# A change to a kernel

A Trainium2 kernel in Tile for eight cores. Each change is traced through the code before it is run; then its result is given, and at the end why.

## The inputs

From the reference program:

~~~python
kernel_name = 'mk_flamingo_gated_d1_seqx_r4_1c551d'
~~~

The reference program's inputs, by name, type and shape, before any split over the cores:

~~~text
x: bfloat16 [32, 128, 256]
ctx_768: bfloat16 [32, 128, 192]
g_xattn: bfloat16 [1]
g_ffn: bfloat16 [1]
L0_xattn_Wq: bfloat16 [256, 1024]
L0_xattn_Wk: bfloat16 [192, 1024]
L0_xattn_Wv: bfloat16 [192, 1024]
L0_xattn_Wo: bfloat16 [1024, 256]
L0_xattn_bo: bfloat16 [256]
L0_ffn_gate_w: bfloat16 [8, 256]
L0_ffn_fc1_w: bfloat16 [8, 1024, 256]
L0_ffn_fc1_b: bfloat16 [8, 1, 1024]
L0_ffn_fc2_w: bfloat16 [8, 1024, 256]
L0_ffn_fc2_b: bfloat16 [8, 1, 256]
~~~

## The kernel

This version passes the check below.

~~~python
import concourse.bass as bass
import concourse.tile as tile
from concourse import mybir
from concourse.replica_groups import get_cc_xor_peer_info
from contextlib import ExitStack
BF = mybir.dt.bfloat16
F32 = mybir.dt.float32
U32 = mybir.dt.uint32
ACT = mybir.ActivationFunctionType
ALU = mybir.AluOpType
AX = mybir.AxisListType
CORES = ("core_a", "core_b", "hbm")
GROUP = [list(range(8))]
def input_shard_spec():
    return {
        "x": (CORES, None, None),
        "ctx_768": (CORES, None, None),
        "L0_ffn_fc1_w": (CORES, None, None),
        "L0_ffn_fc1_b": (CORES, None, None),
        "L0_ffn_fc2_w": (CORES, None, None),
        "L0_ffn_fc2_b": (CORES, None, None),
    }
def kernel(tc, ins, outs):
    nc = tc.nc
    x, ctx = ins["x"], ins["ctx_768"]
    out = outs[0]
    pid = nc.vector.partition_id()
    with ExitStack() as st_:
        cst = st_.enter_context(tc.sbuf_pool(name="cst", bufs=1))
        wk = st_.enter_context(tc.sbuf_pool(name="wk", bufs=3))
        ps = st_.enter_context(tc.psum_pool(name="ps", bufs=1))
        dr = st_.enter_context(tc.tile_pool(name="dr", bufs=1, space=bass.MemoryType.DRAM))
        BUFS = {"s": 2, "st": 2, "o": 2, "tp": 1, "mm": 1}
        def pt(shape, dt, tag):
            return ps.tile(shape, dt, tag=tag, bufs=BUFS[tag], name=tag)
        every = [cst.tile([128, 8, 256], BF, name=f"every{b}") for b in range(4)]
        xd = dr.tile([4096, 256], BF, name="xd")
        yd = dr.tile([8192, 256], BF, name="yd")
        Ea = cst.tile([128, 8, 32], U32, name="Ea")
        st_.enter_context(tc.manual_schedule())
        xinc = []
        yinc = []
        xs = cst.tile([128, 4, 256], BF, name="xs")
        nc.sync.dma_start(out=xs[:], in_=x.rearrange("b p d -> p b d"))
        cs = cst.tile([128, 4, 256], BF, name="cs")
        nc.sync.dma_start(out=cs[:, :, 0:192], in_=ctx.rearrange("b p d -> p b d"))
        wk1 = cst.tile([128, 1024], BF, name="wk1")
        nc.sync.dma_start(out=wk1[:], in_=ins["L0_xattn_Wk"][0:128, :])
        wk2 = cst.tile([128, 2, 256], BF, name="wk2")
        for o in range(2):
            nc.sync.dma_start(out=wk2[o * 64:o * 64 + 64], in_=ins["L0_xattn_Wk"][128:192, :].rearrange("p (a o n) -> o p a n", a=2, o=2)[o])
        wq = cst.tile([128, 2, 1024], BF, name="wq")
        nc.sync.dma_start(out=wq[:], in_=ins["L0_xattn_Wq"].rearrange("(k p) n -> p k n", p=128))
        wv1 = cst.tile([128, 1024], BF, name="wv1")
        nc.sync.dma_start(out=wv1[:], in_=ins["L0_xattn_Wv"][0:128, :])
        wv2 = cst.tile([128, 512], BF, name="wv2")
        for o in range(2):
            nc.sync.dma_start(out=wv2[o * 64:o * 64 + 64], in_=ins["L0_xattn_Wv"][128:192, o * 512:o * 512 + 512])
        gx = cst.tile([128, 2], BF, name="gx")
        nc.sync.dma_start(out=gx[:, 0:1], in_=ins["g_xattn"][None, :].to_broadcast([128, 1]))
        nc.sync.dma_start(out=gx[:, 1:2], in_=ins["g_ffn"][None, :].to_broadcast([128, 1]))
        bo = cst.tile([128, 256], BF, name="bo")
        nc.sync.dma_start(out=bo[:], in_=ins["L0_xattn_bo"][None, :].to_broadcast([128, 256]))
        wo = cst.tile([128, 8, 256], BF, name="wo")
        nc.sync.dma_start(out=wo[:], in_=ins["L0_xattn_Wo"].rearrange("(k p) n -> p k n", p=128))
        gw = cst.tile([8, 256], BF, name="gw")
        nc.sync.dma_start(out=gw[:], in_=ins["L0_ffn_gate_w"][:, :])
        f1 = cst.tile([128, 8, 256], BF, name="f1")
        nc.sync.dma_start(out=f1[:], in_=ins["L0_ffn_fc1_w"][0].rearrange("(k p) d -> p k d", p=128))
        b1r = cst.tile([8, 128], BF, name="b1r")
        nc.sync.dma_start(out=b1r[:], in_=ins["L0_ffn_fc1_b"].rearrange("e o (j p) -> (e o j) p", p=128))
        b2 = cst.tile([128, 256], BF, name="b2")
        nc.sync.dma_start(out=b2[:], in_=ins["L0_ffn_fc2_b"].rearrange("e o d -> (e o) d").to_broadcast([128, 256]))
        w2 = cst.tile([128, 8, 256], BF, name="w2")
        nc.sync.dma_start(out=w2[:], in_=ins["L0_ffn_fc2_w"][0].rearrange("(k p) d -> p k d", p=128))
        ones = cst.tile([128, 512], BF, name="ones")
        nc.vector.memset(ones[:], 1.0)
        io = cst.tile([128, 128], F32, name="io")
        nc.gpsimd.iota(io[:], pattern=[[1, 128]], base=0, channel_multiplier=0, allow_small_or_imprecise_dtypes=True)
        ip = cst.tile([128, 1], F32, name="ip")
        nc.gpsimd.iota(ip[:], pattern=[[0, 1]], base=0, channel_multiplier=1, allow_small_or_imprecise_dtypes=True)
        ident = cst.tile([128, 128], BF, name="ident")
        nc.vector.tensor_scalar(ident[:], io[:], ip[:], None, op0=ALU.is_equal)
        ipm = cst.tile([128, 1], F32, name="ipm")
        sel = cst.tile([128, 8, 128], BF, name="sel")
        ltri = cst.tile([128, 128], BF, name="ltri")
        ltro = cst.tile([128, 128], BF, name="ltro")
        io128 = cst.tile([128, 8], F32, name="io128")
        iob = cst.tile([128, 128], BF, name="iob")
        iw = cst.tile([128, 8, 128], BF, name="iw")
        pidf = cst.tile([128, 1], F32, name="pidf")
        before = cst.tile([128, 8], F32, name="before")
        nc.vector.tensor_scalar(ipm[:], ip[:], 64.0, -64.0, op0=ALU.is_ge, op1=ALU.mult)
        nc.vector.tensor_tensor(ipm[:], ipm[:], ip[:], op=ALU.add)
        nc.vector.tensor_tensor(sel[:], io[:, 0:8, None].to_broadcast([128, 8, 128]), ipm[:, :, None].to_broadcast([128, 8, 128]), op=ALU.is_equal)
        nc.vector.tensor_scalar(ltri[:], io[:], ip[:], None, op0=ALU.is_gt)
        nc.vector.tensor_scalar(ltro[:], io[:], ip[:], 1.0, op0=ALU.is_gt, op1=ALU.subtract)
        nc.vector.scalar_tensor_tensor(ltro[:], ident[:], -8191.0, ltro[:], op0=ALU.mult, op1=ALU.add)
        mhalf = cst.tile([128, 4], F32, name="mhalf")
        nc.gpsimd.memset(mhalf[:], -0.5)
        dump = cst.tile([128, 4], F32, name="dump")
        nc.gpsimd.memset(dump[:], 1.0)
        nc.gpsimd.tensor_tensor(dump[:], dump[:], mhalf[:], op=ALU.pow)
        va = cst.tile([128, 4, 16, 65], BF, name="va")
        nmb = [[cst.tile([128, 128], BF, name=f"nm{i}{h}") for h in range(2)] for i in range(2)]
        for i in range(2):
            for h in range(2):
                nc.gpsimd.memset(nmb[i][h][:], 0.0)
        nc.gpsimd.memset(va[:, :, :, 64:65], 1.0)
        rkk = cst.tile([128, 16], F32, name="rkk")
        nc.gpsimd.memset(rkk[:, 0:8], 1.0)
        nc.gpsimd.memset(rkk[:, 8:16], 0.0)
        dume = cst.tile([128, 1], F32, name="dume")
        nc.scalar.activation(dume[:], ones[:, 0:1], ACT.Exp)
        def warm(n):
            for _ in range(n):
                p = pt([128, 512], F32, "o")
                nc.tensor.matmul(p[:], lhsT=ones[:, 0:128], rhs=ones[:], start=True, stop=True)
        warm(7)
        cT = cst.tile([128, 2, 512], BF, name="cT")
        xT = cst.tile([128, 2, 512], BF, name="xT")
        xn = cst.tile([128, 4, 256], BF, name="xn")
        nc.scalar.copy(cs[:, :, 192:256], cs[:, :, 128:192])
        for b in range(4):
            p = pt([128, 2, 128], BF, "s" if b % 2 else "st")
            for k in range(2):
                nc.tensor.transpose(p[:, k], cs[:, b, k * 128:(k + 1) * 128], ident[:])
            nc.scalar.copy(cT[:, :, b * 128:(b + 1) * 128], p[:])
        warm(2)
        stt = cst.tile([128, 4, 6], F32, name="stt")
        ag = cst.tile([128, 4, 2], F32, name="ag")
        rs = cst.tile([128, 4], F32, name="rs")
        for i in range(5):
            if i < 4:
                nc.vector.bn_stats(stt[:, i], xs[:, i])
            if i > 0:
                nc.vector.bn_aggr(ag[:, i - 1], stt[:, i - 1])
        nc.vector.tensor_scalar(rs[:], ag[:, :, 1], 1e-5, None, op0=ALU.add)
        nc.gpsimd.tensor_tensor(rs[:], rs[:], mhalf[:], op=ALU.pow)
        for b in range(4):
            nc.gpsimd.memset(every[b][:], 0.0)
        nc.gpsimd.tensor_scalar(iob[:], io[:], 1.0, None, op0=ALU.mult)
        nc.gpsimd.tensor_scalar(io128[:], io[:, 0:8], 128.0, None, op0=ALU.mult)
        qT = cst.tile([128, 8, 512], BF, name="qT")
        kT = cst.tile([128, 8, 512], BF, name="kT")
        x2 = cst.tile([128, 4, 256], F32, name="x2")
        xf = cst.tile([128, 4, 256], BF, name="xf")
        xc = cst.tile([128, 4, 256], BF, name="xc")
        r2 = cst.tile([128, 4], F32, name="r2")
        xb = cst.tile([128, 4, 256], F32, name="xb")
        tg = cst.tile([128, 2], F32, name="tg")
        tbo = cst.tile([128, 256], F32, name="tbo")
        mx = cst.tile([128, 4, 8], F32, name="mx")
        ix = cst.tile([128, 4, 8], U32, name="ix")
        def KPROJ(a, tags, act):
            ms = [4 * a + 2 * o + i for i in range(2) for o in range(2)]
            ps_ = [pt([128, 512], F32, t) for t in tags]
            for m, p in zip(ms, ps_):
                nc.tensor.matmul(p[:], lhsT=wk1[:, m * 128:(m + 1) * 128], rhs=cT[:, 0], start=True, stop=False)
            for n, p in enumerate(ps_):
                i, o = n // 2, n % 2
                nc.tensor.matmul(p[:], lhsT=wk2[o * 64:o * 64 + 64, a, i * 128:(i + 1) * 128], rhs=cT[o * 64:o * 64 + 64, 1], start=False, stop=True)
            for m, p, ac in zip(ms, ps_, act):
                (nc.scalar.copy if ac else nc.vector.tensor_copy)(kT[:, m], p[:])
        def QPROJ(m, act, tag):
            p = pt([128, 512], F32, tag)
            for k in range(2):
                nc.tensor.matmul(p[:], lhsT=wq[:, k, m * 128:(m + 1) * 128], rhs=xT[:, k], start=k == 0, stop=k == 1)
            if act:
                nc.scalar.activation(qT[:, m], p[:], ACT.Copy, scale=0.125)
            else:
                nc.vector.tensor_scalar(qT[:, m], p[:], 0.125, None, op0=ALU.mult)
        def VPROJ(b, act, tags, ns=(0, 1)):
            ps_ = [pt([128, 512], F32, t) for t in tags]
            for n, p in zip(ns, ps_):
                nc.tensor.matmul(p[:], lhsT=cT[:, 0, b * 128:(b + 1) * 128], rhs=wv1[:, n * 512:(n + 1) * 512], start=True, stop=False)
            for n, p in zip(ns, ps_):
                nc.tensor.matmul(p[:], lhsT=cT[n * 64:n * 64 + 64, 1, b * 128:(b + 1) * 128], rhs=wv2[n * 64:n * 64 + 64], start=False, stop=True)
            for n, p in zip(ns, ps_):
                (nc.scalar.copy if act[n] else nc.vector.tensor_copy)(va[:, b, n * 8:(n + 1) * 8, 0:64], p[:].rearrange("p (h d) -> p h d", d=64))
        KPROJ(0, ("s", "s", "st", "st"), (True, True, True, True))
        for b in range(4):
            nc.vector.tensor_scalar(xn[:, b], xs[:, b], ag[:, b, 0:1], rs[:, b:b + 1], op0=ALU.subtract, op1=ALU.mult)
        for b in range(4):
            p = pt([128, 2, 128], BF, "o")
            for k in range(2):
                nc.tensor.transpose(p[:, k], xn[:, b, k * 128:(k + 1) * 128], ident[:])
            nc.vector.tensor_copy(xT[:, :, b * 128:(b + 1) * 128], p[:])
        for m in range(4):
            QPROJ(m, m % 2 == 1, ("tp", "mm", "o", "o")[m])
        state = {}
        def hk(t, b, g, i):
            o, c0 = (g % 2) * 64, 4 * (g // 2)
            return t[o:o + 64, c0 + i, b * 128:(b + 1) * 128]
        def S(b, h):
            pair = [pt([128, 4, 128], F32, "s") for _ in range(2)]
            for i in range(4):
                for j in range(2):
                    nc.tensor.matmul(pair[j][:, i], lhsT=hk(qT, b, 2 * h + j, i), rhs=hk(kT, b, 2 * h + j, i), start=True, stop=True)
            for j in range(2):
                c = j * 64 + 4 * h
                nc.vector.tensor_reduce(nmb[b % 2][h][:, c:c + 4], pair[j][:], axis=AX.X, op=ALU.max, negate=True)
        def NT(b, h):
            p = pt([128, 128], BF, "mm")
            nc.tensor.transpose(p[:], nmb[b % 2][h][:], ident[:])
            ngm = wk.tile([128, 128], BF, name="ngm", bufs=4)
            nc.scalar.copy(ngm[:], p[:])
            state["ngm", b, h] = ngm
        def ST(b, h):
            pair = [pt([128, 4, 128], F32, "st") for _ in range(2)]
            ngm = state["ngm", b, h]
            for i in range(4):
                for j in range(2):
                    nc.tensor.matmul(pair[j][:, i], lhsT=sel[j * 64:j * 64 + 64, 4 * h + i], rhs=ngm[j * 64:j * 64 + 64], start=True, stop=False)
                for j in range(2):
                    nc.tensor.matmul(pair[j][:, i], lhsT=hk(kT, b, 2 * h + j, i), rhs=hk(qT, b, 2 * h + j, i), start=False, stop=True)
            for j in range(2):
                pr = wk.tile([128, 4, 128], BF, name="pr", bufs=4)
                nc.scalar.activation(pr[:], pair[j][:], ACT.Exp)
                state["pr", b, 2 * h + j] = pr
        def PV(b, h):
            if h == 0:
                state["on", b] = wk.tile([128, 16, 64], BF, name="on", bufs=3)
            on = state["on", b]
            pair, rc = [], []
            for j in range(2):
                pr = state["pr", b, 2 * h + j]
                p = pt([128, 4, 65], F32, "o")
                for i in range(4):
                    nc.tensor.matmul(p[:, i], lhsT=pr[:, i], rhs=va[:, b, 8 * h + 2 * i + j], start=True, stop=True)
                pair.append(p)
            for j in range(2):
                r = wk.tile([128, 4, 1], F32, name="rc", bufs=4)
                nc.vector.reciprocal(r[:], pair[j][:, :, 64:65])
                rc.append(r)
            for j in range(2):
                nc.vector.tensor_tensor(on[:].rearrange('p (m o) d -> p m o d', o=2)[:, 4 * h:4 * h + 4, j], pair[j][:, :, 0:64], rc[j][:].to_broadcast([128, 4, 64]), op=ALU.mult)
        def OT(b, h, tag="tp", act=True):
            onf = state["on", b][:].rearrange("p h d -> p (h d)")
            p = pt([128, 4, 128], BF, tag)
            for k in range(4):
                nc.tensor.transpose(p[:, k], onf[:, (4 * h + k) * 128:(4 * h + k + 1) * 128], ident[:])
            oT = wk.tile([128, 4, 128], BF, name="oT", bufs=8)
            (nc.scalar.copy if act else nc.vector.tensor_copy)(oT[:], p[:])
            state["oT", b, h] = oT
        def WO(b):
            p = pt([128, 256], F32, "s")
            for k in range(8):
                nc.tensor.matmul(p[:], lhsT=state["oT", b, k // 4][:, k % 4], rhs=wo[:, k], start=k == 0, stop=k == 7)
            nc.vector.scalar_tensor_tensor(x2[:, b], p[:], tg[:, 0:1], xb[:, b], op0=ALU.mult, op1=ALU.add)
        def LN1(b):
            st2 = wk.tile([128, 6], F32, name="st2")
            nc.vector.bn_stats(st2[:], x2[:, b])
            state["st2", b] = st2
        def LN2(b):
            ag2 = wk.tile([128, 2], F32, name="ag2", bufs=4)
            nc.vector.bn_aggr(ag2[:], state["st2", b][:])
            nc.vector.tensor_scalar(xc[:, b], x2[:, b], ag2[:, 0:1], None, op0=ALU.subtract)
            state["ag2", b] = ag2
        def R2(b):
            ag2 = state["ag2", b]
            nc.vector.tensor_scalar(r2[:, b:b + 1], ag2[:, 1:2], 1e-5, None, op0=ALU.add)
            nc.gpsimd.tensor_tensor(r2[:, b:b + 1], r2[:, b:b + 1], mhalf[:, 0:1], op=ALU.pow)
            nr = wk.tile([128, 1], F32, name="nr", bufs=4)
            nc.gpsimd.tensor_tensor(nr[:], ag2[:, 0:1], r2[:, b:b + 1], op=ALU.mult)
            nc.gpsimd.tensor_scalar(nr[:], nr[:], -1.0, None, op0=ALU.mult)
            state["nr", b] = nr
        def XF(b):
            nc.scalar.activation(xf[:, b], x2[:, b], ACT.Identity, scale=r2[:, b:b + 1], bias=state["nr", b][:])
        def SEND(b):
            xinc.append(cc.remote_dma_broadcast_einops(xd[:].rearrange("(r b p) d -> b r p d", r=8, b=4)[b], xf[:, b], remote_sem=sx, repeat="R p f -> S R p f", exact_deps=True))
        def RTa(b, tag):
            p = pt([128, 2, 128], BF, tag)
            for k in range(2):
                nc.tensor.transpose(p[:, k], xc[:, b, k * 128:(k + 1) * 128], ident[:])
            xfT = wk.tile([128, 2, 128], BF, name="xfT", bufs=2)
            nc.scalar.copy(xfT[:], p[:])
            state["xfT", b] = xfT
        def RTb(b, tag):
            xfT = state["xfT", b]
            lg = pt([128, 8], F32, tag)
            for k in range(2):
                nc.tensor.matmul(lg[:], lhsT=xfT[:, k], rhs=gT[:, k], start=k == 0, stop=k == 1)
            nc.vector.max(mx[:, b], lg[:])
            nc.vector.max_index(ix[:, b], mx[:, b], lg[:])
        cc = st_.enter_context(tc.collective(replica_groups=GROUP, shared_outs=[xd[:], yd[:], Ea[:]] + [t[:] for t in every], sems=8))
        sx, se, sy, sz = cc.sems[0:4]
        sv = cc.sems[4:8]
        gT = cst.tile([128, 2, 8], BF, name="gT")
        w1 = cst.tile([128, 2, 8, 128], BF, name="w1")
        b1T = cst.tile([128, 8], F32, name="b1T")
        def W1(k, act):
            p = pt([128, 2, 2, 128], BF, "s" if k % 4 else "st")
            for i in range(2):
                for d in range(2):
                    nc.tensor.transpose(p[:, d, i], f1[:, k + i, d * 128:(d + 1) * 128], ident[:])
            (nc.scalar.copy if act else nc.vector.tensor_copy)(w1[:, :, k:k + 2], p[:])
        def TINY():
            p = pt([128, 2, 8], BF, "tp")
            for k in range(2):
                nc.tensor.transpose(p[:, k], gw[:, k * 128:(k + 1) * 128], ident[0:8, 0:8])
            nc.scalar.copy(gT[:], p[:])
            p = pt([128, 8], BF, "tp")
            nc.tensor.transpose(p[:], b1r[:], ident[0:8, 0:8])
            nc.scalar.copy(b1T[:], p[:])
        KPROJ(1, ("st", "st", "tp", "mm"), (True, True, False, True))
        S(0, 0)
        for m in range(4, 8):
            QPROJ(m, m != 5, ("o", "o", "st", "st")[m - 4])
        NT(0, 0)
        VPROJ(0, (True, True), ("o", "o"))
        S(0, 1)
        VPROJ(1, (True, True), ("o", "o"))
        nc.scalar.activation(tg[:], gx[:], ACT.Tanh)
        nc.gpsimd.tensor_scalar(tbo[:], bo[:], tg[:, 0:1], None, op0=ALU.mult)
        for b in range(4):
            nc.gpsimd.tensor_tensor(xb[:, b], xs[:, b], tbo[:], op=ALU.add)
        nc.gpsimd.tensor_copy(iw[:], iob[:, None, :].to_broadcast([128, 8, 128]))
        for t in range(8):
            ST(t // 2, t % 2)
            if t == 7:
                OT(2, 0, act=False)
            if t >= 1:
                PV((t - 1) // 2, (t - 1) % 2)
            if t + 1 < 8:
                NT((t + 1) // 2, (t + 1) % 2)
            if t == 0:
                VPROJ(2, (True, True), ("o", "o"))
                VPROJ(3, (True, True), ("tp",), (0,))
            if t == 1:
                VPROJ(3, (True, True), ("tp",), (1,))
            if 2 <= t < 6:
                OT((t - 2) // 2, t % 2)
            if t + 2 < 8:
                S((t + 2) // 2, t % 2)
            if t == 2:
                nc.vector.tensor_copy(before[:], rkk[:, bass.ds(8 - pid, 8)])
                nc.vector.tensor_copy(pidf[:], io[:, bass.ds(pid, 1)])
        WO(0)
        OT(2, 1, "mm", act=False)
        LN1(0)
        WO(1)
        LN2(0)
        PV(3, 1)
        R2(0)
        OT(3, 0)
        LN1(1)
        LN2(1)
        TINY()
        RTa(0, "st")
        XF(0)
        SEND(0)
        WO(2)
        OT(3, 1, "mm")
        RTb(0, "st")
        RTa(1, "st")
        R2(1)
        LN1(2)
        LN2(2)
        XF(1)
        SEND(1)
        WO(3)
        RTb(1, "st")
        LN1(3)
        LN2(3)
        RTa(2, "st")
        RTb(2, "st")
        R2(2)
        XF(2)
        SEND(2)
        RTa(3, "st")
        RTb(3, "st")
        R2(3)
        inc = cc.remote_dma_broadcast_einops(Ea[:], ix[:].rearrange("p b j -> p (b j)"), remote_sem=se, repeat="R p f -> S p R f")
        XF(3)
        SEND(3)
        cc.wait_inc(sx, sum(xinc), acquire=[xd[:]])
        E = ix[:, :, 0:2]
        cc.wait_inc(se, inc, acquire=[Ea[:]])
        Ev = Ea[:].rearrange("p r (b j) -> p r b j", j=8)[:, :, :, 0:2]
        M = cst.tile([128, 4, 2, 8], BF, name="M")
        nc.vector.tensor_tensor(M[:], E[:, :, :, None].to_broadcast([128, 4, 2, 8]), io[:, None, None, 0:8].to_broadcast([128, 4, 2, 8]), op=ALU.is_equal)
        df = cst.tile([128, 4], F32, name="df")
        nc.vector.tensor_tensor(df[:], mx[:, :, 1], mx[:, :, 0], op=ALU.subtract)
        nc.vector.tensor_tensor(df[:], df[:], r2[:], op=ALU.mult)
        ee = cst.tile([128, 4], F32, name="ee")
        nc.scalar.activation(ee[:], df[:], ACT.Exp)
        dn = cst.tile([128, 4], F32, name="dn")
        nc.vector.tensor_scalar(dn[:], ee[:], 1.0, None, op0=ALU.add)
        nc.vector.reciprocal(dn[:], dn[:])
        nc.vector.tensor_scalar(dn[:], dn[:], tg[:, 1:2], None, op0=ALU.mult)
        nc.vector.tensor_tensor(ee[:], dn[:], ee[:], op=ALU.mult)
        mk = cst.tile([128, 2, 8, 4], BF, name="mk")
        nc.vector.tensor_scalar(mk[:], Ev.rearrange("p r b j -> p j r b"), pidf[:], None, op0=ALU.is_equal)
        mkf = mk[:].rearrange("p j r b -> p (j r b)")
        pB = pt([128, 64], F32, "s")
        nc.tensor.matmul(pB[:], lhsT=ones[:, 0:128], rhs=mkf, start=True, stop=True)
        pA = pt([128, 64], F32, "st")
        nc.tensor.matmul(pA[:], lhsT=ltro[:], rhs=mkf, start=True, stop=True)
        far = cst.tile([128, 64], F32, name="far")
        scn = cst.tile([128, 64], F32, name="scn")
        nc.vector.tensor_tensor_scan(scn[:], ones[:, 0:64], pB[:], 8191.0, ALU.mult, ALU.add)
        nc.vector.tensor_tensor(far[:], pA[:], scn[:], op=ALU.add)
        lmu = cst.tile([128, 32], U32, name="lmu")
        nc.vector.tensor_tensor(lmu[:], far[:, 0:32], far[:, 32:64], op=ALU.min)
        lpu = cst.tile([128, 32], U32, name="lpu")
        nc.vector.tensor_scalar(lpu[:], lmu[:], 127, None, op0=ALU.bitwise_and)
        pw = cst.tile([128, 4, 8, 128], BF, name="pw")
        for q in (1, 3, 0, 2):
            (nc.gpsimd.tensor_copy if q == 2 else nc.scalar.copy)(pw[:, q], lpu[:, q * 8:q * 8 + 8, None].to_broadcast([128, 8, 128]))
        lm = cst.tile([128, 32], F32, name="lm")
        nc.vector.tensor_tensor(lm[:], lmu[:], lpu[:], op=ALU.subtract)
        B = cst.tile([128, 32, 2, 8], BF, name="B")
        Bq = cst.tile([128, 32, 8], F32, name="Bq")
        nc.vector.tensor_tensor(Bq[:], lm[:, :, None].to_broadcast([128, 32, 8]), io128[:, None, :].to_broadcast([128, 32, 8]), op=ALU.is_equal)
        nc.vector.tensor_scalar(B[:, :, 1], Bq[:], ip[:], None, op0=ALU.mult)
        nc.vector.tensor_tensor(B[:, :, 0], Bq[:], io[:, 0:32, None].to_broadcast([128, 32, 8]), op=ALU.mult)
        A = cst.tile([128, 32, 128], BF, name="A")
        pI = pt([128, 2, 8], F32, "mm")
        for q in (1, 2, 3, 0):
            nc.vector.tensor_tensor(A[:, q * 8:(q + 1) * 8], iw[:], pw[:, q], op=ALU.is_equal)
            for t in range(q * 8, q * 8 + 8):
                nc.tensor.matmul(pI[:].rearrange("p a b -> p (a b)"), lhsT=A[:, t], rhs=B[:, t].rearrange("p a b -> p (a b)"), start=t == 8, stop=t == 7)
            if q in (1, 2):
                W1(2 * q - 2, True)
                warm(1)
        idf = cst.tile([128, 16], F32, name="idf")
        nc.vector.tensor_copy(idf[:], pI[:].rearrange("p a b -> p (a b)"))
        idx = cst.tile([128, 8], U32, name="idx")
        nc.vector.scalar_tensor_tensor(idx[:], idf[:, 0:8], 128.0, idf[:, 8:16], op0=ALU.mult, op1=ALU.add)
        gt = cst.tile([128, 8, 256], BF, name="gt")
        for j in range(8):
            nc.gpsimd.indirect_dma_start(out=gt[:, j], out_offset=None, in_=xd[:], in_offset=bass.IndirectOffsetOnAxis(ap=idx[:, j:j + 1], axis=0), bounds_check=4095, oob_is_err=False)
        W1(4, True)
        W1(6, True)
        Ma = cst.tile([128, 8, 4, 2, 8], BF, name="Ma")
        for r in range(8):
            nc.vector.tensor_tensor(Ma[:, r], Ev[:, r, :, :, None].to_broadcast([128, 4, 2, 8]), io[:, None, None, 0:8].to_broadcast([128, 4, 2, 8]), op=ALU.is_equal)
        warm(3)
        pc = pt([128, 512], F32, "mm")
        nc.tensor.matmul(pc[:], lhsT=ones[:, 0:128], rhs=Ma[:].rearrange("p r b j e -> p (r b j e)"), start=True, stop=True)
        call = cst.tile([128, 8, 16], F32, name="call")
        nc.vector.tensor_reduce(call[:].rearrange("p r f -> p (r f)").rearrange("p (r j e) -> p r j e", r=8, j=2), pc[:].rearrange("p (r b j e) -> p r j e b", r=8, b=4, j=2), axis=AX.X, op=ALU.add)
        base = cst.tile([128, 16], F32, name="base")
        tmp = cst.tile([128, 16, 8], F32, name="tmp")
        nc.vector.tensor_tensor(tmp[:], call[:].rearrange("p r f -> p f r"), before[:, None, :].to_broadcast([128, 16, 8]), op=ALU.mult)
        nc.vector.tensor_reduce(base[:], tmp[:], axis=AX.X, op=ALU.add)
        tot = cst.tile([128, 8], F32, name="tot")
        nc.vector.tensor_reduce(tot[:], call[:, :, 0:8].rearrange("p r f -> p f r"), axis=AX.X, op=ALU.add)
        nc.vector.tensor_tensor(base[:, 8:16], base[:, 8:16], tot[:], op=ALU.add)
        pp = pt([128, 4, 16], F32, "mm")
        for b in range(4):
            for c in range(b):
                nc.tensor.matmul(pp[:, b], lhsT=ones[:, 0:128], rhs=M[:, c].rearrange("p j e -> p (j e)"), start=c == 0, stop=False)
            nc.tensor.matmul(pp[:, b], lhsT=ltri[:], rhs=M[:, b].rearrange("p j e -> p (j e)"), start=b == 0, stop=True)
        warm(4)
        lo = cst.tile([128, 8, 8], F32, name="lo")
        lof = lo[:].rearrange("p (b j) e -> p b (j e)", b=4)
        nc.vector.tensor_tensor(lof, pp[:], base[:, None, :].to_broadcast([128, 4, 16]), op=ALU.add)
        nc.vector.tensor_tensor(lo[:], lo[:], M[:].rearrange("p b j e -> p (b j) e"), op=ALU.mult)
        ol = cst.tile([128, 8], F32, name="ol")
        nc.vector.tensor_reduce(ol[:], lo[:], axis=AX.X, op=ALU.add)
        ok = cst.tile([128, 4, 2], F32, name="ok")
        okf = ok[:].rearrange("p b j -> p (b j)")
        nc.vector.tensor_scalar(okf, ol[:], 1024.0, None, op0=ALU.is_lt)
        olu = cst.tile([128, 8], U32, name="olu")
        nc.vector.tensor_scalar(olu[:], ol[:], 1023.0, None, op0=ALU.min)
        olp = cst.tile([128, 8], U32, name="olp")
        nc.vector.tensor_scalar(olp[:], olu[:], 127, None, op0=ALU.bitwise_and)
        e128 = cst.tile([128, 8], F32, name="e128")
        nc.vector.tensor_scalar(e128[:].rearrange("p (b j) -> p b j", j=2), E, 128.0, None, op0=ALU.mult)
        nc.vector.scalar_tensor_tensor(e128[:], olp[:], -7.0, e128[:], op0=ALU.mult, op1=ALU.add)
        row = cst.tile([128, 8], U32, name="row")
        nc.vector.scalar_tensor_tensor(row[:], olu[:], 8.0, e128[:], op0=ALU.mult, op1=ALU.add)
        tmx = cst.tile([128, 1], F32, name="tmx")
        nc.vector.tensor_reduce(tmx[:], tot[:], axis=AX.X, op=ALU.max)
        late = cst.tile([128, 1], U32, name="late")
        nc.vector.tensor_scalar(late[:], tmx[:], 768.0, None, op0=ALU.is_gt)
        nc.vector.tensor_tensor(ok[:, :, 0], ok[:, :, 0], dn[:], op=ALU.mult)
        nc.vector.tensor_tensor(ok[:, :, 1], ok[:, :, 1], ee[:], op=ALU.mult)
        BLOCKS = [(0, 1), (1, 2), (3, 2), (5, 2), (7, 1)]
        def DT(i):
            c0, n = BLOCKS[i]
            p = pt([128, 2, n, 128], BF, "tp")
            for c in range(n):
                for d in range(2):
                    nc.tensor.transpose(p[:, d, c], gt[:, c0 + c, d * 128:(d + 1) * 128], ident[:])
            dT = wk.tile([128, 2, 256], BF, name="dT", bufs=2)
            nc.scalar.copy(dT[:, :, 0:n * 128], p[:].rearrange("p d c t -> p d (c t)"))
            return dT
        yg = [[cst.tile([128, 256], BF, name=f"yg{b}{j}") for j in range(2)] for b in range(4)]
        def GATHER(b, j, n):
            nc.gpsimd.indirect_dma_start(out=yg[b][j][:], out_offset=None, in_=yd[0:n, :], in_offset=bass.IndirectOffsetOnAxis(ap=row[:, 2 * b + j:2 * b + j + 1], axis=0), bounds_check=n - 1, oob_is_err=False)
        ydv = yd[:].rearrange("(c r p) d -> c r p d", r=8, c=8)
        dT = DT(0)
        for i, (c0, n) in enumerate(BLOCKS):
            w = n * 128
            hT = wk.tile([128, 8, 256], BF, name="hT", bufs=2)
            for m in range(0, 8, 2):
                p = pt([128, 2, 256], F32, "s" if m % 4 else "st")
                for j in range(2):
                    for d in range(2):
                        nc.tensor.matmul(p[:, j, 0:w], lhsT=w1[:, d, m + j], rhs=dT[:, d, 0:w], start=d == 0, stop=d == 1)
                nc.scalar.activation(hT[:, m, 0:w], p[:, 0, 0:w], ACT.Relu, bias=b1T[:, m:m + 1])
                nc.vector.tensor_scalar(hT[:, m + 1, 0:w], p[:, 1, 0:w], b1T[:, m + 1:m + 2], 0.0, op0=ALU.add, op1=ALU.max)
            if i + 1 < len(BLOCKS):
                dT = DT(i + 1)
            for c in range(n):
                p = pt([128, 256], F32, "o")
                y = wk.tile([128, 256], BF, name="y", bufs=4)
                if c0 + c == 7:
                    cc.wait_inc(sy, sum(yinc[:6]), acquire=[yd[0:6144, :]])
                    for b in range(4):
                        GATHER(b, 0, 6144)
                for m in range(8):
                    nc.tensor.matmul(p[:], lhsT=hT[:, m, c * 128:(c + 1) * 128], rhs=w2[:, m], start=m == 0, stop=m == 7)
                nc.vector.tensor_tensor(y[:], p[:], b2[:], op=ALU.add)
                yinc.append(cc.remote_dma_broadcast_einops(ydv[c0 + c], y[:], remote_sem=sy if c0 + c < 6 else sz, repeat="R p f -> S R p f", exact_deps=True))
        cc.wait_inc(sz, sum(yinc[6:]), acquire=[yd[6144:8192, :]])
        flag = nc.values_load(late[0:1, 0:1], engines=[mybir.EngineType.Pool], min_val=0, max_val=1)
        with tc.If(flag != 0):
            for b in range(4):
                GATHER(b, 0, 8192)
        fins = []
        for b in range(4):
            GATHER(b, 1, 8192)
        for b in range(4):
            fin = wk.tile([128, 256], BF, name="fin", bufs=4)
            nc.vector.scalar_tensor_tensor(x2[:, b], yg[b][0][:], ok[:, b, 0:1], x2[:, b], op0=ALU.mult, op1=ALU.add)
            fins.append(fin)
        for b in range(4):
            nc.vector.scalar_tensor_tensor(fins[b][:], yg[b][1][:], ok[:, b, 1:2], x2[:, b], op0=ALU.mult, op1=ALU.add)
        for b in range(4):
            for arm in tc.SwitchCoreId([mybir.EngineType.Pool, mybir.EngineType.SP], n=128):
                r = arm.logical % 8
                if r:
                    peer = get_cc_xor_peer_info(arm.logical, r, node_id_4=arm.node_id_4)
                    cc.remote_dma(every[b][:, r], fins[b][:], remote_sem=sv[b], pid=peer.peer_pid, routing_id=peer.peer_routing_id, dma_engine_mask=peer.peer_dma_mask)
                else:
                    inc = sum(bin(get_cc_xor_peer_info(arm.logical ^ q, q, node_id_4=arm.node_id_4).peer_dma_mask).count("1") for q in range(1, 8))
                    cc.wait_inc(sv[b], inc, acquire=[every[b][:]])
                    ob = out.rearrange("(r b) p d -> b p r d", b=4)[b]
                    nc.sync.dma_start(out=ob[:, 0], in_=fins[b][:])
                    nc.sync.dma_start(out=ob[:, 1:8], in_=every[b][:, 1:8])
~~~

## The check

Each version is built for the chip and then run in the instruction-level simulator with its race detector on. The run must end, and the outputs must be finite and agree with the reference within bounds. A version can fail by a data race, a semaphore race, a deadlock, NaN or inf, wrong values, a read of memory that it has not written, or a refusal by the build. The simulator fills memory that was never written with NaN and refuses most reads of bytes that still belong to an earlier tile. Tile gives a tile its slot at its first write; tiles of one tag take their slots in the order in which the code first writes them, while other ready work may be reordered; a deadlock over slots is found when the kernel is built.

## Change 1, to the kernel above

~~~diff
--- before.py
+++ after.py
@@ -243,11 +243,14 @@
             oT = wk.tile([128, 4, 128], BF, name="oT", bufs=8)
             (nc.scalar.copy if act else nc.vector.tensor_copy)(oT[:], p[:])
             state["oT", b, h] = oT
-        def WO(b):
-            p = pt([128, 256], F32, "s")
-            for k in range(8):
-                nc.tensor.matmul(p[:], lhsT=state["oT", b, k // 4][:, k % 4], rhs=wo[:, k], start=k == 0, stop=k == 7)
-            nc.vector.scalar_tensor_tensor(x2[:, b], p[:], tg[:, 0:1], xb[:, b], op0=ALU.mult, op1=ALU.add)
+        def WOh(b, h):
+            if h == 0:
+                state["wo", b] = pt([128, 256], F32, "s")
+            p = state["wo", b]
+            for k in range(4):
+                nc.tensor.matmul(p[:], lhsT=state["oT", b, h][:, k], rhs=wo[:, 4 * h + k], start=h + k == 0, stop=4 * h + k == 7)
+            if h == 1:
+                nc.vector.scalar_tensor_tensor(x2[:, b], p[:], tg[:, 0:1], xb[:, b], op0=ALU.mult, op1=ALU.add)
         def LN1(b):
             st2 = wk.tile([128, 6], F32, name="st2")
             nc.vector.bn_stats(st2[:], x2[:, b])
@@ -308,13 +311,7 @@
         for m in range(4, 8):
             QPROJ(m, m != 5, ("o", "o", "st", "st")[m - 4])
         NT(0, 0)
-        VPROJ(0, (True, True), ("o", "o"))
         S(0, 1)
-        VPROJ(1, (True, True), ("o", "o"))
-        nc.scalar.activation(tg[:], gx[:], ACT.Tanh)
-        nc.gpsimd.tensor_scalar(tbo[:], bo[:], tg[:, 0:1], None, op0=ALU.mult)
-        for b in range(4):
-            nc.gpsimd.tensor_tensor(xb[:, b], xs[:, b], tbo[:], op=ALU.add)
         nc.gpsimd.tensor_copy(iw[:], iob[:, None, :].to_broadcast([128, 8, 128]))
         for t in range(8):
             ST(t // 2, t % 2)
@@ -325,10 +322,22 @@
             if t + 1 < 8:
                 NT((t + 1) // 2, (t + 1) % 2)
             if t == 0:
-                VPROJ(2, (True, True), ("o", "o"))
+                VPROJ(0, (True, False), ("o", "o"))
+                VPROJ(1, (False, False), ("tp",), (0,))
+                VPROJ(1, (False, False), ("tp",), (1,))
+            if t == 1:
+                VPROJ(2, (True, False), ("tp",), (0,))
+                VPROJ(2, (True, False), ("tp",), (1,))
+            if t == 2:
                 VPROJ(3, (True, True), ("tp",), (0,))
-            if t == 1:
+            if t == 3:
                 VPROJ(3, (True, True), ("tp",), (1,))
+                nc.scalar.activation(tg[:], gx[:], ACT.Tanh)
+                nc.gpsimd.tensor_scalar(tbo[:], bo[:], tg[:, 0:1], None, op0=ALU.mult)
+                for b in range(4):
+                    nc.gpsimd.tensor_tensor(xb[:, b], xs[:, b], tbo[:], op=ALU.add)
+            if t == 6:
+                WOh(0, 0)
             if 2 <= t < 6:
                 OT((t - 2) // 2, t % 2)
             if t + 2 < 8:
@@ -336,44 +345,42 @@
             if t == 2:
                 nc.vector.tensor_copy(before[:], rkk[:, bass.ds(8 - pid, 8)])
                 nc.vector.tensor_copy(pidf[:], io[:, bass.ds(pid, 1)])
-        WO(0)
+        WOh(0, 1)
+        PV(3, 1)
         OT(2, 1, "mm", act=False)
         LN1(0)
-        WO(1)
+        OT(3, 0)
+        WOh(1, 0)
+        WOh(1, 1)
         LN2(0)
-        PV(3, 1)
-        R2(0)
-        OT(3, 0)
-        LN1(1)
-        LN2(1)
         TINY()
         RTa(0, "st")
-        XF(0)
-        SEND(0)
-        WO(2)
+        WOh(2, 0)
         OT(3, 1, "mm")
+        LN1(1)
+        WOh(2, 1)
+        LN2(1)
         RTb(0, "st")
         RTa(1, "st")
-        R2(1)
+        WOh(3, 0)
+        WOh(3, 1)
         LN1(2)
         LN2(2)
-        XF(1)
-        SEND(1)
-        WO(3)
         RTb(1, "st")
         LN1(3)
+        RTa(2, "st")
         LN2(3)
-        RTa(2, "st")
+        R2(0)
+        R2(1)
         RTb(2, "st")
-        R2(2)
-        XF(2)
-        SEND(2)
         RTa(3, "st")
         RTb(3, "st")
+        inc = cc.remote_dma_broadcast_einops(Ea[:], ix[:].rearrange("p b j -> p (b j)"), remote_sem=se, repeat="R p f -> S p R f")
+        R2(2)
         R2(3)
-        inc = cc.remote_dma_broadcast_einops(Ea[:], ix[:].rearrange("p b j -> p (b j)"), remote_sem=se, repeat="R p f -> S p R f")
-        XF(3)
-        SEND(3)
+        for b in range(4):
+            XF(b)
+            SEND(b)
         cc.wait_inc(sx, sum(xinc), acquire=[xd[:]])
         E = ix[:, :, 0:2]
         cc.wait_inc(se, inc, acquire=[Ea[:]])
@@ -416,14 +423,13 @@
         nc.vector.tensor_scalar(B[:, :, 1], Bq[:], ip[:], None, op0=ALU.mult)
         nc.vector.tensor_tensor(B[:, :, 0], Bq[:], io[:, 0:32, None].to_broadcast([128, 32, 8]), op=ALU.mult)
         A = cst.tile([128, 32, 128], BF, name="A")
+        W1(0, True)
+        W1(2, True)
         pI = pt([128, 2, 8], F32, "mm")
         for q in (1, 2, 3, 0):
             nc.vector.tensor_tensor(A[:, q * 8:(q + 1) * 8], iw[:], pw[:, q], op=ALU.is_equal)
             for t in range(q * 8, q * 8 + 8):
                 nc.tensor.matmul(pI[:].rearrange("p a b -> p (a b)"), lhsT=A[:, t], rhs=B[:, t].rearrange("p a b -> p (a b)"), start=t == 8, stop=t == 7)
-            if q in (1, 2):
-                W1(2 * q - 2, True)
-                warm(1)
         idf = cst.tile([128, 16], F32, name="idf")
         nc.vector.tensor_copy(idf[:], pI[:].rearrange("p a b -> p (a b)"))
         idx = cst.tile([128, 8], U32, name="idx")
@@ -439,6 +445,12 @@
         warm(3)
         pc = pt([128, 512], F32, "mm")
         nc.tensor.matmul(pc[:], lhsT=ones[:, 0:128], rhs=Ma[:].rearrange("p r b j e -> p (r b j e)"), start=True, stop=True)
+        pp = pt([128, 4, 16], F32, "s")
+        for b in range(4):
+            for c in range(b):
+                nc.tensor.matmul(pp[:, b], lhsT=ones[:, 0:128], rhs=M[:, c].rearrange("p j e -> p (j e)"), start=c == 0, stop=False)
+            nc.tensor.matmul(pp[:, b], lhsT=ltri[:], rhs=M[:, b].rearrange("p j e -> p (j e)"), start=b == 0, stop=True)
+        warm(2)
         call = cst.tile([128, 8, 16], F32, name="call")
         nc.vector.tensor_reduce(call[:].rearrange("p r f -> p (r f)").rearrange("p (r j e) -> p r j e", r=8, j=2), pc[:].rearrange("p (r b j e) -> p r j e b", r=8, b=4, j=2), axis=AX.X, op=ALU.add)
         base = cst.tile([128, 16], F32, name="base")
@@ -448,12 +460,6 @@
         tot = cst.tile([128, 8], F32, name="tot")
         nc.vector.tensor_reduce(tot[:], call[:, :, 0:8].rearrange("p r f -> p f r"), axis=AX.X, op=ALU.add)
         nc.vector.tensor_tensor(base[:, 8:16], base[:, 8:16], tot[:], op=ALU.add)
-        pp = pt([128, 4, 16], F32, "mm")
-        for b in range(4):
-            for c in range(b):
-                nc.tensor.matmul(pp[:, b], lhsT=ones[:, 0:128], rhs=M[:, c].rearrange("p j e -> p (j e)"), start=c == 0, stop=False)
-            nc.tensor.matmul(pp[:, b], lhsT=ltri[:], rhs=M[:, b].rearrange("p j e -> p (j e)"), start=b == 0, stop=True)
-        warm(4)
         lo = cst.tile([128, 8, 8], F32, name="lo")
         lof = lo[:].rearrange("p (b j) e -> p b (j e)", b=4)
         nc.vector.tensor_tensor(lof, pp[:], base[:, None, :].to_broadcast([128, 4, 16]), op=ALU.add)
~~~

### Trace

1. Hunks in order.
 a. `WO(b)` becomes `WOh(b, h)`: one "s" PSUM tile kept in `state["wo", b]`, four matmuls per half.
 b. The prologue loses VPROJ(0), VPROJ(1), the Tanh, `tbo` and the `xb` adds.
 c. The t loop gains VPROJ(0) and VPROJ(1) on tags "o" and "tp", has VPROJ(2) moved to "tp" at t == 1 and VPROJ(3) moved to t == 2 and t == 3, and gains Tanh/`tbo`/`xb` at t == 3 and `WOh(0, 0)` at t == 6.
 d. The tail is reordered: WOh, LN1, LN2, RTa, RTb; R2 moves late; the `Ea` broadcast precedes all four SENDs.
 e. W1(0) and W1(2) (tags "st", "s") move ahead of `pI`; two `warm(1)` go.
 f. `pp` moves from "mm" to "s", directly after `pc`; `warm(4)` becomes `warm(2)`.

2. WOh arithmetic. The old loop had k = 0..7 with `oT[b, k // 4][:, k % 4]` and `wo[:, k]`. The new one has h = 0: k = 0..3, `wo` 0..3; h = 1: k = 0..3, `wo` 4..7. `start=h + k == 0` holds only at h = 0, k = 0; at h = 1, k = 0 it is 1. `stop=4 * h + k == 7` holds only at h = 1, k = 3. There is one start and one stop per b, and all eight products add. The drain to `x2[:, b]` runs only at h == 1. Every old WO(0..3) call has both halves: (0,0) in the loop, (0,1), (1,0), (1,1), (2,0), (2,1), (3,0), (3,1) in the tail.

3. Can the open group of WOh(0, 0) be disturbed? The Trainium skill's PSUM page says a first matmul clears the written-bits of its whole bank in the quadrants it writes. The group lives in an "s" slot, and a live tile keeps its bank. Later first writes before WOh(0, 1): at t = 6, `if t + 2 < 8` is false, so no S; at t = 7, ST(3,1) uses "st", OT(2,0) "tp", PV(3,0) "o". No "s" tile is taken, and none of the others can land in that bank. For WO(2), between the halves come only OT(3,1) on "mm" and LN1(1); for b = 1 and 3 the halves are adjacent. No intrusion, and no slot wait on an open group.

4. Are the `oT` inputs there? OT(0,0) is at t = 2, OT(0,1) at 3, OT(1,0) at 4, OT(1,1) at 5, OT(2,0) at 7, OT(2,1) and OT(3,0) before WOh(1,0), OT(3,1) after WOh(2,0) and before WOh(2,1). WOh(0,0) at t = 6 and WOh(2,0) each find theirs. `bufs=8` holds all eight without reuse. OT(3,0) needs heads 0..7 of `on` for b = 3: `4 * h:4 * h + 4` with h = 0, pairs of heads, written by PV(3,0) at t = 7. OT(2,1) needs PV(2,1), at t = 6. OT(3,1) follows PV(3,1).

5. Does V reach PV in time? t = 0: VPROJ(0) both halves, VPROJ(1) halves 0 and 1. t = 1: PV(0,0) reads `va[:, 0]`; then VPROJ(2) both halves. t = 2: PV(0,1), VPROJ(3) half 0. t = 3: PV(1,0) reads `va[:, 1]`, then VPROJ(3) half 1. t = 5: PV(2,0) reads `va[:, 2]`. t = 7: PV(3,0) reads `va[:, 3]`, complete since t = 3. All four b have both `ns` halves. `act[n]` for `ns=(1,)` indexes a two-element tuple. Column 64 is the early gpsimd memset. The False entries make `nc.vector.tensor_copy` from one PSUM input to bf16 SBUF, which is legal for VectorE.

6. Do the "tp" and "o" slots circulate? "tp" has one slot, and from KPROJ(1) to TINY its users are: KPROJ(1), VPROJ(1) twice, VPROJ(2) twice, VPROJ(3) at t = 2, OT(0,0), VPROJ(3) at t = 3, OT(0,1), OT(1,0), OT(1,1), OT(2,0), OT(3,0), TINY. Each tile is drained inside its own function before the next is written. "o" over the same stretch: QPROJ(4), QPROJ(5), VPROJ(0) two, then PV pairs; again each call drains its own. In VPROJ(0) both tiles are filled before either is drained, which fits two slots. No cycle.

7. Tanh and `xb` at t == 3: is any reader earlier? The readers of `tg[:, 0:1]` and `xb` are the `scalar_tensor_tensor` in WOh at h == 1, first at WOh(0,1) after the loop, and `tbo` right after Tanh. `tg[:, 1:2]` is read for `dn`, later. Tanh shares `exp_and_others` per the ScalarE page, and a load is inserted where needed anyway. Closed by position.

8. The LN/RT tail. `st2` bufs 3: at most one lives at a time (LN1(0), LN2(0), LN1(1), LN2(1), and so on). `ag2` is now held from LN2(b) to R2(b): R2(0) comes after LN2(3), so four are alive against `bufs=4`. That is exact and does not overflow. With three, LN2(3) would have waited on R2(0). `nr`: four alive from R2 to XF, `bufs=4`, also exact. `xfT` bufs 2: each RTa is followed by its RTb before the next RTa.
 Order per b: LN2(0) < RTa(0); LN2(1) < RTa(1); LN2(2) < RTa(2); LN2(3) < RTa(3). LN1(b) follows WOh(b,1) for each b. TINY writes `gT` before RTb(0). "st" tiles are drained by `xfT` copy or by `max`/`max_index`.

9. Does anything read `r2` before R2? XF(b) is after all R2. `df[:] * r2[:]` is after SEND(3). RTa uses `xc`, only centred, so routing does not need `r2`. R2(2) and R2(3) after the `Ea` send do not touch `ix`.

10. `Ea` broadcast ahead of the sends: does a count change? It uses `se`, sends use `sx`; `xinc` still collects four entries before `cc.wait_inc(sx, sum(xinc), ...)`. `inc` is consumed by `cc.wait_inc(se, inc, ...)` before its reassignment at the end. Its source `ix` has all four b written by RTb(0..3) ahead of it. `Ea` is still listed in `shared_outs`. No semaphore shares increments with another stream. Every core issues these sends before its `cc.wait_inc` calls on `sx` and `se`, so those two waits cannot block the cores against each other. Nothing printed makes the broadcast rely on an earlier SEND.

11. W1 moves. W1(0) takes "st", W1(2) takes "s"; `pB` and `pA` are drained by `scn` and `far`, earlier. All of `w1` is still written: k = 0, 2, 4, 6. `pI` keeps `start=t == 8`, `stop=t == 7` over q in (1, 2, 3, 0): first t = 8, last t = 7. `A` and `B` are untouched.

12. `pp` on "s": 4 × 16 × 4 = 256 bytes, inside a bank. Previous "s" users W1(2) and W1(6) are drained by scalar copies. It reads `M`, `ones`, `ltri`, all written. Per b the group runs start to stop before the next b starts, so a cleared bit hits only closed groups. The next "s" writes come in the BLOCKS loop; `lof` reads `pp` before that in code, and needs only `base`, from `pc` on "mm". That drain depends on nothing in the BLOCKS loop, so the slot is freed.
 Is `pc` on "mm" overwritten by something? The old `pp` was the only successor; now none is.

13. Weighing. No unordered access, early read, or count mismatch emerged. The riskiest new accesses are the four-deep hold of `ag2`, closed by `name="ag2", bufs=4`, and the group open across t = 6 and 7, closed by `if t + 2 < 8`. The forecast is a pass, with residual doubt on the unseen remote-DMA helper's ordering.

Verdict before the run: it passes the check (chance of passing: 88 in 100).

### Result

The version passed the check.

## Why change 1 passed

A near version deadlocked:

~~~text
concourse.bass_interp.DeadlockException: Deadlock detected!
Tile tp_414 (needed by I-416, InstMatmult from kernel.py::176) is waiting for a slot of tag 'tp' (without tag= or offset=, a tile's tag is its name) of pool 'ps' (bufs=1); all of that tag's slots are held by tp_413.
If the tiles on a line above must be live at the same time, raise bufs= for their tag or give some of them another tag.
Core 0, ins I-417, InstMatmult from kernel.py::178 deadlocked waiting for instruction I-416, InstMatmult from kernel.py::176 to start in instruction I-417
[cut]
~~~

From that version to this one:

~~~diff
--- before.py
+++ after.py
@@ -324,7 +324,9 @@
             if t == 0:
                 VPROJ(0, (True, False), ("o", "o"))
-                VPROJ(1, (False, False), ("tp", "tp"))
+                VPROJ(1, (False, False), ("tp",), (0,))
+                VPROJ(1, (False, False), ("tp",), (1,))
             if t == 1:
-                VPROJ(2, (True, False), ("tp", "tp"))
+                VPROJ(2, (True, False), ("tp",), (0,))
+                VPROJ(2, (True, False), ("tp",), (1,))
             if t == 2:
                 VPROJ(3, (True, True), ("tp",), (0,))
~~~

The easiest place to break was the moved VPROJ calls on tag "tp", whose `BUFS` entry is 1. `VPROJ` takes every tile in `tags` first, runs `start=True` matmuls into all of them, then the `stop=True` matmuls, and only then the copies into `va`. With two "tp" tags the second tile's first matmul needs the only slot. That slot is freed by the first tile's drain, which needs its `stop=True` matmul, written after the second tile's first matmul on the same engine, and `tc.manual_schedule()` keeps each engine to the written order.

The near version had `VPROJ(1, (False, False), ("tp", "tp"))`, and the message shows this: `tp_414` waits for tag 'tp' (bufs=1), held by `tp_413`, and I-417 waits for I-416 to start.

Here each call takes one "tp" tile: `("tp",), (0,)` then `("tp",), (1,)`. Each half is started, stopped and copied before the next tile is written. `VPROJ(0, (True, False), ("o", "o"))` keeps both tiles live, which fits because "o" has 2 slots. `act[n]` and `n * 64`, `n * 512` are indexed by n, so the single half uses its own weights and engine. The rule comes from the code and the message.

On a chip. No chip run of this version is shown, and a pass in the simulator leaves that open.

The trace in hindsight. Step 6 decided it: "Each tile is drained inside its own function before the next is written", with two tiles of "o" fitting two slots. It closes the right risk, though it did not spell out that a two-tile call on "tp" would deadlock.



Step 10 rested on the printed calls of `cc.remote_dma_broadcast_einops`, whose own code is not shown. The pass settles, for the simulator, the doubt about sending `Ea` before the four `SEND` calls.

To carry over. When, under `tc.manual_schedule()`, a call that fills several PSUM tiles before draining any is moved to another tag, check that the tag's slot count covers the tiles one call holds at once; otherwise raise `bufs=`, give some of them another tag, or split the call so each tile is drained first.
